# A change to a kernel

A Trainium2 kernel in raw Bass for eight cores. Each change is traced through the code before it is run; then its result is given, and at the end why.

## The inputs

From the reference program:

~~~python
kernel_name = 'mk_seq_postln_d1_jaxref_2048_c16edf'
def setup_inputs(seed: int = 0):
    np.random.seed(seed)
    _w = jnp.asarray
    def _L0_attn_setup():
        import jax, jax.numpy as jnp
        import numpy as np
        N_HEAD = 16
        N_KV_HEAD = 4
        WINDOW = 256
        ROPE_BASE = 10000.0
        def _rotate_half(x):
            h = x.shape[-1] // 2
            return jnp.concatenate([-x[..., h:], x[..., :h]], axis=-1)
        def _rope_cos_sin(T, D):
            inv_freq = 1.0 / ROPE_BASE ** (jnp.arange(0, D, 2, dtype=jnp.float32) / D)
            t = jnp.arange(T, dtype=jnp.float32)
            freqs = t[:, None] * inv_freq[None, :]
            emb = jnp.concatenate([freqs, freqs], axis=-1)
            return (jnp.cos(emb)[None, None], jnp.sin(emb)[None, None])
        def _masks(T, w):
            tq = jnp.arange(T)
            tk = jnp.arange(T)
            causal = tk[None, :] <= tq[:, None]
            i_blk = tq // w * w
            k_start = jnp.maximum(0, i_blk - w // 2)
            upper = tq - (i_blk - k_start)
            local = (tk[None, :] >= k_start[:, None]) & (tk[None, :] <= upper[:, None])
            return (causal, local)
        key = jax.random.key(seed)
        k0, k1, k2, k3, k4 = jax.random.split(key, 5)
        B, T, C = (1, 2048, 2048)
        D = C // N_HEAD
        s = 0.02
        return {'x': jax.random.normal(k0, (B, T, C), dtype=jnp.float32), 'wq': jax.random.normal(k1, (C, N_HEAD * D), dtype=jnp.float32) * s, 'wk': jax.random.normal(k2, (C, N_KV_HEAD * D), dtype=jnp.float32) * s, 'wv': jax.random.normal(k3, (C, N_KV_HEAD * D), dtype=jnp.float32) * s, 'wo': jax.random.normal(k4, (C, C), dtype=jnp.float32) * s}
    _L0_attn_in = _L0_attn_setup()
    def _L0_ffn_setup():
        import jax, jax.numpy as jnp
        import numpy as np
        LN_EPS = 1e-05
        L2_EPS = 1e-12
        def _l2norm(v, axis):
            n = jnp.sqrt(jnp.sum(v * v, axis=axis, keepdims=True))
            return v / jnp.maximum(n, L2_EPS)
        key = jax.random.key(seed)
        ks = jax.random.split(key, 4)
        B, N, D, E, S, H = (8, 2048, 2048, 16, 128, 512)
        x = jax.random.normal(ks[0], (B, N, D), dtype=jnp.float32)
        mu = jax.random.normal(ks[1], (D, E, S), dtype=jnp.float32) / np.sqrt(D)
        W1 = jax.random.normal(ks[2], (E, D, H), dtype=jnp.float32) * np.sqrt(2.0 / D)
        W2 = jax.random.normal(ks[3], (E, H, D), dtype=jnp.float32) * np.sqrt(2.0 / (H + D))
        return {'x': x, 'gamma': jnp.ones((D,), jnp.float32), 'beta': jnp.zeros((D,), jnp.float32), 'mu': mu, 'scale': jnp.ones((1,), jnp.float32), 'W1': W1, 'b1': jnp.zeros((E, H), jnp.float32), 'W2': W2, 'b2': jnp.zeros((E, D), jnp.float32)}
    _L0_ffn_in = _L0_ffn_setup()
    _d = {
        "L0_attn_x": _L0_attn_in["x"],
        "L0_attn_wq": _L0_attn_in["wq"],
        "L0_attn_wk": _L0_attn_in["wk"],
        "L0_attn_wv": _L0_attn_in["wv"],
        "L0_attn_wo": _L0_attn_in["wo"],
        "L0_ffn_gamma": _L0_ffn_in["gamma"],
        "L0_ffn_beta": _L0_ffn_in["beta"],
        "L0_ffn_mu": _L0_ffn_in["mu"],
        "L0_ffn_scale": _L0_ffn_in["scale"],
        "L0_ffn_W1": _L0_ffn_in["W1"],
        "L0_ffn_b1": _L0_ffn_in["b1"],
        "L0_ffn_W2": _L0_ffn_in["W2"],
        "L0_ffn_b2": _L0_ffn_in["b2"],
    }
    _x0 = _d["L0_attn_x"]
    _d["L0_attn_x"] = jax.random.normal(jax.random.fold_in(jax.random.key(seed), 1), (16, 2048, 2048), dtype=_x0.dtype)
    del _x0
    return _d
~~~

## The kernel

This version passes the check below. Parts that the changes do not touch are left out, as marked.

~~~python
import numpy as np
import ml_dtypes
import contextlib
import concourse.bass as bass
import concourse.mybir as mybir
from concourse.bass_utils import run_bass_kernel_spmd
F32 = mybir.dt.float32
BF16 = mybir.dt.bfloat16
F16 = mybir.dt.float16
U8 = mybir.dt.uint8
AF = mybir.ActivationFunctionType
ALU = mybir.AluOpType
AX = mybir.AxisListType
BF = ml_dtypes.bfloat16
T = 2048
C = 2048
NH = 16
NKV = 4
NE = 16
HH = 512
NCH = 16
NELEM = 2
# ... lines 23 to 41 left out
        ident=np.eye(128, dtype=BF),
    )
class Prog:
    def __init__(self):
        self.queue = {e: [] for e in ENGINES}
        self.count = {}
        self.passed = {}
    def wait(self, eng, toks):
        for t in toks:
            if t is None:
                continue
            if isinstance(t, list):
                self.wait(eng, t)
                continue
            sem, val = t
            if self.passed.get((eng, sem), 0) < val:
                self.passed[eng, sem] = val
                self.queue[eng].append((None, sem, val))
    def op(self, eng, fn, *toks, sem=None, by=1):
        self.wait(eng, toks)
        if sem is None:
            self.queue[eng].append((fn, None, 0))
            return None
        self.count[sem] = self.count.get(sem, 0) + by
        self.queue[eng].append((fn, sem, by))
        return (sem, self.count[sem])
    def pe(self, fn, *toks, inc=False):
        return self.op("tensor", fn, *toks, sem="T" if inc else None)
    def act(self, fn, *toks):
        return self.op("scalar", fn, *toks, sem="S")
# ... lines 72 to 78 stand in the diff
    def last(self, eng):
        return (OWN[eng], self.count[OWN[eng]])
    def replay(self, name, e, sems):
        for fn, sem, n in self.queue[name]:
            if fn is None:
                e.wait_ge(sems[sem], n)
            else:
                inst = fn(e)
                if sem is not None:
                    inst.then_inc(sems[sem], n)
def build_program():
# ... lines 90 to 92 left out
    IN, MID = "ExternalInput", "Internal"
# ... lines 94 to 108 left out
    d_out = dram("out", [NELEM, T, C], F32, "ExternalOutput")
    d_x1 = dram("x1sp", [NELEM, T, C], F32, MID)
    d_xln = dram("xlnsp", [NELEM, T, C], BF16, MID)
    d_et = dram("etsp", [NCH, 128, 2048], BF16, MID)
# ... lines 113 to 117 left out
    with st:
# ... lines 119 to 121 left out
        def v(off, dtype, cols):
            esz = {F32: 4, BF16: 2, F16: 2}[dtype]
            assert off % 4 == 0 and off + cols * esz <= TOTAL, (off, cols)
            return AR[:, off:off + cols * esz].bitcast(dtype)
        WO, XT, RING, RP, QB = 0, 65536, 81920, 94208, 102400
        KT, VA, OT, LOC = 120832, 137216, 153856, 170240
        Y, XL, GAM, EB, CONST = 174336, 190720, 194816, 203008, 218880
# ... lines 129 to 131 left out
        cosv = v(RP, F16, 512)
        sinv = v(RP + 1024, F16, 512)
        qraw = [v(RP + 2048 + i * 2048, F32, 512) for i in range(2)]
        t1v = v(RP + 6144, BF16, 512)
        t2v = v(RP + 7168, BF16, 512)
        qb = [v(QB + i * 1024, BF16, 512) for i in range(18)]
        kT = [v(KT + i * 4096, BF16, 2048) for i in range(NKV)]
# ... lines 139 to 146 left out
        gamv = v(GAM, BF16, 2048)
        betv = v(GAM + 4096, BF16, 2048)
        mus = v(EB + 7936, BF16, 2048)
        musq = v(EB + 7936 + 4096, BF16, 1024)
        muinv = v(EB + 7936 + 6144, F32, 128)
        ident = v(CONST, BF16, 128)
# ... lines 153 to 160 stand in the diff
        pw = v(CONST + 1224, F32, 2)
        rs = v(CONST + 1232, F32, 2)
        nb = v(CONST + 1240, F32, 1)
        mhalf = v(CONST + 1244, F32, 2)
# ... lines 165 to 174 left out
        rtmp = v(CONST + 1984, F32, 16)
        mhalf16 = v(CONST + 2048, F32, 16)
        RE, RMU, RXL, MISC = 0, 65536, 131072, 196608
# ... lines 178 to 182 left out
        siT = [v(RMU + 40960 + i * 8192, BF16, 4096).rearrange("p (c s) -> p c s", c=16)
               for i in range(3)]
        rx = [v(RXL + n * 4096, BF16, 2048) for n in range(NCH)]
        xlnT = [v(212992, BF16, 2048), v(208896, BF16, 2048)]
        etst = v(204800, BF16, 2048)
        hv = [v(MISC + i * 1024, BF16, 512) for i in range(2)]
# ... lines 189 to 195 stand in the diff
        p = Prog()
        clock = [0]
        later = []
        def after(n, fn):
            later.append((clock[0] + n, len(later), fn))
        def tick():
            clock[0] += 1
            due = [x for x in later if x[0] <= clock[0]]
            later[:] = [x for x in later if x[0] > clock[0]]
            for _, _, fn in sorted(due, key=lambda x: x[:2]):
                fn()
# ... lines 207 to 219 left out
        p.wait("scalar", [t_const])
        p.wait("tensor", [t_const, tc0])
        p.wait("gpsimd", [t_const, tc0])
# ... lines 223 to 239 stand in the diff
        t_ring_pe = [None] * 4
        t_ring_st = [None] * 4
        t_cache = {}
        t_xT_pe = [None]
        t_rope = [None]
        t_t12 = [None]
        t_kT = {}
        t_v = {}
        t_q = {}
        t_q_pe = [None] * 18
        t_qraw = [None, None]
        rn_q = [0]
        q_made = set()
# ... lines 253 to 263 left out
        def load_slab(k):
# ... lines 265 to 267 left out
            if k < NSLAB:
                t = p.dma("gpsimd", f"D_ringc{i}", ring[i], d_qkv[s], t_ring_pe[i], t_ring_st[i])
                t_ring_st[i] = p.dma("sync", f"D_cst{i}", d_qkvc[s], ring[i], t)
                t_cache[s] = t_ring_st[i]
            else:
# ... lines 273 to 295 stand in the diff
            assert slab_seq[k] == s
            b = take_pr(hold=True)
# ... lines 298 to 307 left out
            held[0] = None
            load_slab(k + 4)
# ... lines 310 to 321 stand in the diff
            used[0] += 1
            assert slab_seq[k] == 4 + kv
# ... lines 324 to 335 left out
            t_ring_pe[k % 4] = tm
            held[0] = None
# ... lines 338 to 347 stand in the diff
        t_wo = [None]
        t_oT = {}
        t_oT_pe = [None, None]
        t_y_free = [None, None]
        t_gb = [None]
        t_xl_st = [None]
        t_xl = {}
        t_x1 = {}
        t_yx = {}
        def load_y(i, nt):
            el, n = i // 8, (i % 8) * 2 + nt
            t_yx[i, nt] = p.dma("sync", f"D_y{nt}", yv[nt], d_x[el, n * 128:(n + 1) * 128, :],
                                t_y_free[nt])
        def ln_stats(t_st, s6):
            t = p.dve(lambda e: e.bn_aggr(out=mv, in_=s6), t_st, t_norm[0])
            t = p.dve(lambda e: e.tensor_scalar(out=pw[:, 0:1], in0=mv[:, 1:2], scalar1=LN_EPS,
                                                scalar2=None, op0=ALU.add), t)
            t = p.dve(lambda e: e.reciprocal(out=tmp1, in_=pw[:, 0:1]), t)
            return p.dve(lambda e: e.tensor_scalar(out=pw[:, 1:2], in0=mv[:, 1:2], scalar1=tmp1,
                                                   scalar2=LN_EPS, op0=ALU.mult, op1=ALU.add), t)
        def ln_pow(t):
            return p.pool(lambda e: e.tensor_tensor(out=rs, in0=pw, in1=mhalf, op=ALU.pow), t)
        def ln_bias(t):
            return p.dve(lambda e: e.tensor_scalar(out=nb, in0=mv[:, 0:1], scalar1=rs[:, 0:1],
                                                   scalar2=-1.0, op0=ALU.mult, op1=ALU.mult), t)
        def out_item(i, nt, dg):
            b = take_pr(hold=True)
            tm = None
            for h in range(NH):
                tm = p.pe(lambda e, b=b, h=h, dg=dg, nt=nt, i=i: e.matmul(
                    out=pr[b], lhsT=oT[i % 2][:, nt, h, :],
                    rhs=wo[h][:, dg * 512:(dg + 1) * 512], start=h == 0, stop=h == NH - 1),
                    t_wo[0], t_oT[i, h // 2], pr_free[b], inc=h == NH - 1)
                if h % 4 == 3 and h < 15:
                    yield 1.05
            t_oT_pe[i % 2] = tm
            held[0] = None
# ... lines 385 to 391 stand in the diff
            yield 1.05
        def ln1(i, nt, t6):
            el, n = i // 8, (i % 8) * 2 + nt
            y = yv[nt]
            xl = xlb[nt]
            tok = {}
            tok["w"] = ln_stats(t6, st6)
            def power():
                tok["p"] = ln_pow(tok["w"])
            def bias():
                tok["b"] = ln_bias(tok["p"])
            def apply():
                tx = p.act(lambda e: e.activation(out=y, in_=y, func=AF.Identity, bias=nb,
                                                  scale=rs[:, 0:1]), tok["b"])
# ... lines 406 to 422 stand in the diff
                t_xl[el, n] = t_xl_st[0]
                t_y_free[nt] = [t_xl_st[0], tok["m"]]
# ... lines 425 to 434 stand in the diff
        t_eb_all = [None]
        t_os_pe = [None, None]
        def att_window(i):
            el, w = i // 8, i % 8
            G = i // 2
# ... lines 440 to 538 left out
            def turn(pair):
                b = take_pr()
                pb = pr[b].bitcast(BF16)
                src = osv[pair % 2]
                tm = None
                for x in range(4):
                    tm = p.pe(lambda e, pb=pb, src=src, x=x: e.transpose(
                        pb[:, x * 128:(x + 1) * 128], src[:, x * 128:(x + 1) * 128], ident),
                        t_blk[pair * 2, 0], t_blk[pair * 2, 1], t_blk[pair * 2 + 1, 0],
                        t_blk[pair * 2 + 1, 1], pr_free[b], inc=x == 3)
                t_os_pe[pair % 2] = tm
                ta = p.act(lambda e, pb=pb, pair=pair, i=i: e.activation(
# ... lines 551 to 557 stand in the diff
            c_p = [0.067 * (2 * w + 2), 0.067 * (2 * w + 4)]
            for h in range(NH + 1):
                if h < NH:
                    want_q(G, h)
# ... lines 562 to 590 left out
        def mu_item(e_):
            tok = {"tm": None}
            def square(hf):
                tok["q"] = p.dve(lambda e, hf=hf: e.tensor_tensor(
                    out=musq, in0=mus[:, hf * 1024:(hf + 1) * 1024],
                    in1=mus[:, hf * 1024:(hf + 1) * 1024], op=ALU.mult), t_mu_in[e_], tok["tm"])
            def add_up(hf):
                b = take_pr()
                tm = None
                for c in range(8):
                    tm = p.pe(lambda e, b=b, c=c: e.matmul(
                        out=pr[b][:, 0:128], lhsT=ones, rhs=musq[:, c * 128:(c + 1) * 128],
                        start=c == 0, stop=c == 7), tok["q"], pr_free[b], inc=c == 7)
                tok["tm"] = tm
                if hf == 0:
                    t = p.dve(lambda e, b=b: e.tensor_copy(out=muinv, in_=pr[b][:, 0:128]), tm)
                    tok["s"] = t
                else:
# ... lines 609 to 615 stand in the diff
                t = p.dve(lambda e: e.tensor_scalar(out=muinv, in0=muinv, scalar1=1e-12,
                                                    scalar2=None, op0=ALU.max), tok["s"])
                t = p.dve(lambda e: e.reciprocal(out=muinv, in_=muinv), t)
                tok["s"] = p.dve(lambda e: e.tensor_tensor(
                    out=mus.rearrange("p (c s) -> p c s", c=16),
                    in0=mus.rearrange("p (c s) -> p c s", c=16),
                    in1=muinv.unsqueeze(1).broadcast_to([128, 16, 128]), op=ALU.mult), t)
            def store():
                t_mu_st[0] = p.dma("sync", "D_must", d_muc[e_], mus, tok["s"])
# ... lines 625 to 635 stand in the diff
            load_xT(0, x)
            if x == 0:
# ... lines 638 to 642 left out
        for it in [qk_item(0, 0), qk_item(0, 1), qk_item(0, 2), qk_item(0, 3),
                   v_item(0, 0), v_item(0, 1), v_item(0, 2), v_item(0, 3),
                   q_item(0, 0), q_item(0, 1)]:
# ... lines 646 to 650 left out
        def precast(j):
            e_ = j // 2
            src, dst = ((d_w1, d_w1c), (d_w2, d_w2c))[j % 2]
            t_w12.append(p.dma("gpsimd", "D_pre", dst[e_], src[e_]))
# ... lines 655 to 661 stand in the diff
        def plain_items(i):
            G = i // 2
            out = [("o", i - 1, nt, dg) for nt in range(2) for dg in range(4)] if i else []
            if i == 0:
                yield from [("q", 0, h) for h in range(2, 16)]
            if i % 2 == 0 and G < 7:
# ... lines 668 to 670 left out
                kv = []
                if G != 3:
                    kv = [("k", G + 1, s) for s in range(4)] + [("v", G + 1, s) for s in range(4)]
# ... lines 674 to 681 left out
            elif G < 7:
# ... lines 683 to 686 left out
                    yield qs[n]
                if G < 6 and G != 3:
# ... lines 689 to 695 stand in the diff
        att = [None]
        proj = [None]
# ... lines 698 to 705 left out
        def step_proj():
            c = next(proj[0], None)
            if c is None:
                proj[0] = None
                return
            spent[1] += c
# ... lines 712 to 718 stand in the diff
                if kind == "q":
                    _, G, h = it
                    if G > 0 and h >= 2:
                        while (2 * G - 1, h - 2) not in s_made:
# ... lines 723 to 738 left out
                else:
                    for x in range(4):
                        load_xT(it[1], x)
                    load_cs(it[1])
        for i in range(16):
            w = i % 8
# ... lines 745 to 751 stand in the diff
                first = [qk_item(4, s) for s in range(4)] + [v_item(4, kv) for kv in range(4)]
                outs = [out_item(7, nt, dg) for nt in range(2) for dg in range(4)]
                for it in [x for two in zip(first, outs) for x in two]:
                    for _ in it:
# ... lines 756 to 774 left out
        t_att_end = [t_att[0], p.last("gpsimd"), p.last("scalar"), p.last("vector")]
        t_proj_end = [*t_ring_pe, t_rope[0], t_q[7, 15]]
        sl_tok = {}
        def load_mu_slab(j, *toks):
            sl_tok[j] = p.dma("sync", f"D_sl{j}", slab[j], d_muc[j], t_mu_all[j], *toks)
        rx_tok = {}
        def load_xln(el, n, *toks):
            rx_tok[n] = p.dma("sync", f"D_rx{n}", rx[n], d_xln[el, n * 128:(n + 1) * 128, :],
# ... lines 783 to 839 stand in the diff
                for c in range(NCH):
                    for s in range(2):
                        tm = p.pe(lambda e, pair=pair, s=s, c=c, xt=xt: e.matmul(
                            out=sc[pair][:, s * 512:(s + 1) * 512],
# ... lines 844 to 850 stand in the diff
                ta = p.act(lambda e, pair=pair, n=n, r=rn[el]: e.activation(
                    out=Eg[:, pair * 4:pair * 4 + 4, n, :],
                    in_=sc[pair].rearrange("p (g c) -> p g c", g=4), func=AF.Exp,
                    bias=negS, scale=r[:, n:n + 1], accum_out=rsp[:, n, pair:pair + 1]),
# ... lines 855 to 858 left out
            def turn_e(n, hf):
                pb = pr[hf].bitcast(BF16)
# ... lines 861 to 870 left out
                tr = p.dve(lambda e, hf=hf, n=n: e.tensor_reduce(
                    out=csp[:, n, hf * 8:hf * 8 + 8],
                    in_=etst[:, hf * 1024:(hf + 1) * 1024].rearrange("p (s q) -> p s q", s=8),
                    axis=AX.X, op=ALU.add), t)
                if hf == 1:
                    ts = p.dma("sync", "D_etst", d_et[n], etst, t)
# ... lines 877 to 891 stand in the diff
                if n:
                    turn_e(n - 1, 1)
            t_log_end = tl
# ... lines 895 to 902 stand in the diff
                src = d_w1c[e_, s] if s < 4 else d_w2c[e_, s - 4]
                w_tok[k] = p.dma("sync", f"D_sl{k % 10}", slab[k % 10], src, t_sl_pe[k % 10],
                                 t_w12_all)
            for k in range(10):
# ... lines 907 to 912 stand in the diff
                for s in range(2):
                    c = cp * 2 + s
                    for n in range(NCH):
                        tm = p.pe(lambda e, b=b, s=s, c=c, n=n, gp=gp: e.matmul(
                            out=ob[b][:, s * 256:(s + 1) * 256],
                            lhsT=rx[n][:, c * 128:(c + 1) * 128], rhs=Eg[:, gp, n, :],
                            start=n == 0, stop=n == NCH - 1),
                            t_e[n, gp // 4], rx_tok[n], ob_free[b], inc=s == 1 and n == NCH - 1)
                t = p.act(lambda e, b=b, gp=gp, cp=cp: e.activation(
                    out=siT[gp % 3][:, cp * 2:cp * 2 + 2, :],
                    in_=ob[b].rearrange("p (c s) -> p c s", c=2), func=AF.Copy),
# ... lines 924 to 932 stand in the diff
            def load_b2(e_):
                t_b2[e_] = p.dma("sync", f"D_b2{e_ % 2}", b2v[e_ % 2],
                                 d_b2[e_:e_ + 1, :].partition_broadcast(128), t_b2_free[e_ % 2])
            t_h = {}
# ... lines 937 to 943 stand in the diff
            so = [sc[1][:, 0:512], sc[1][:, 512:1024], pr[0], pr[1]]
            so_free = [sc_free[1], sc_free[1], pr_free[0], pr_free[1]]
            t_csi = [None]
            t_so = {}
            def w1(e_):
# ... lines 949 to 971 stand in the diff
                    tm = p.pe(lambda e, c=c, e_=e_: e.transpose(
                        hpT[:, c * 128:(c + 1) * 128], hv[e_ % 2][:, c * 128:(c + 1) * 128], ident),
                        t_h[e_], hpT_free[0], inc=c == 3)
                t_hv_free[e_ % 2] = tm
                t = None
                for c in range(4):
                    t = p.act(lambda e, c=c, e_=e_: e.activation(
                        out=hT[e_ % 2][:, c * 128:(c + 1) * 128],
                        in_=hpT[:, c * 128:(c + 1) * 128], func=AF.Gelu,
                        bias=b1v[:, e_ * 4 + c:e_ * 4 + c + 1]), tm, t_hT_free[e_ % 2])
                hpT_free[0] = t
                t_hT[e_] = t
# ... lines 984 to 990 stand in the diff
                            rhs=slab[k % 10][:, dg * 512:(dg + 1) * 512],
                            start=c == 0, stop=c == 3),
                            t_hT[e_], w_tok[k], so_free[dg], inc=dg == 3)
                    t_sl_pe[k % 10] = tm
                    load_w(k + 10)
                t_hT_free[e_ % 2] = tm
                t = None
                for dg in range(4):
                    t = p.dve(lambda e, dg=dg, e_=e_: e.tensor_tensor(
                        out=sout[e_][:, dg * 512:(dg + 1) * 512], in0=so[dg],
# ... lines 1001 to 1008 stand in the diff
                if cp == 0:
                    turn_e(NCH - 1, 0)
                if cp == 1:
# ... lines 1012 to 1015 left out
                    t = p.dve(lambda e: e.tensor_tensor(
                        out=rtmp, in0=rsp[:, :, 0:1].rearrange("p n k -> p (n k)"),
                        in1=rsp[:, :, 1:2].rearrange("p n k -> p (n k)"), op=ALU.add),
                        t_e[NCH - 1, 1])
                    t_rsi = p.dve(lambda e: e.reciprocal(out=rsi, in_=rtmp), t)
                    so_free[2], so_free[3] = pr_free[0], pr_free[1]
# ... lines 1022 to 1072 stand in the diff
                    for s in range(NE):
                        tm = p.pe(lambda e, q=q, dg=dg, s=s, n=n: e.matmul(
                            out=q[dg], lhsT=rx[n][:, s * 128:(s + 1) * 128],
# ... lines 1076 to 1079 left out
                    tv = p.dve(lambda e, q=q, dg=dg, n=n, y=ysl: e.scalar_tensor_tensor(
# ... lines 1081 to 1083 left out
                    t6 = p.dve(lambda e, y=ysl, dg=dg, s6=(st6, st6b)[n % 2]: e.bn_stats(
                        out=s6[:, dg * 6:(dg + 1) * 6], in_=y), tv, t_s6[n % 2])
                    tick()
                after(1, lambda n=n, t6=t6: ln2(n, t6))
                if el == 0:
# ... lines 1089 to 1102 stand in the diff
        sems = {s: E(nc.semaphore(s)) for s in sorted(p.count)}
        block = E(nc.Block())
        @block.sync
        def _(e):
            p.replay("sync", e, sems)
        @block.tensor
        def _(e):
            p.replay("tensor", e, sems)
        @block.scalar
        def _(e):
            p.replay("scalar", e, sems)
        @block.vector
        def _(e):
# ... lines 1116 to 1127 left out
    w1 = f32("L0_ffn_W1").reshape(NE, 4, 4, 128, HH).transpose(0, 1, 3, 2, 4)
# ... lines 1129 to 1138 left out
        scale=np.ascontiguousarray(f32("L0_ffn_scale").reshape(1, 1)),
# ... lines 1140 to 1147 left out
    for core in range(8):
# ... lines 1149 to 1156 left out
~~~

## The check

Each version is built for the chip and then run in the instruction-level simulator with its race detector on. The run must end, and the outputs must be finite and agree with the reference within bounds. A version can fail by a data race, a semaphore race, a deadlock, NaN or inf, wrong values, a read of memory that it has not written, or a refusal by the build. The simulator fills memory that was never written with NaN and refuses most reads of bytes that still belong to an earlier tile. The race detector takes semaphore waits and drains, with what follows from them, as order. Queue order serves between TensorE's matmuls and transposes, except in the row-tile case below; on another engine it does not order a compute instruction's write after an earlier compute instruction's read, whatever the distance. It also counts as data races, when nothing orders them, two engines on one PSUM bank and 32-partition quadrant, reads included; two matmuls from different row tiles of one tiling mode into one bank and quadrant; and two Pool instructions in which different Q7 cores both read or both write the same 16 partitions, the cores being counted from each operand's start partition. A wait on an engine's compute instruction covers its earlier compute instructions. Most reads of SBUF or PSUM bytes last written under another tensor's name are refused, padding included.

## Change 1, to the kernel above

~~~diff
--- before.py
+++ after.py
@@ -72,7 +72,8 @@
     def dve(self, fn, *toks):
         return self.op("vector", fn, *toks, sem="V")
     def pool(self, fn, *toks):
-        return self.op("gpsimd", fn, *toks, sem="G")
+        before = self.last("gpsimd") if "G" in self.count else None
+        return self.op("gpsimd", fn, *toks, before, sem="G")
     def dma(self, eng, sem, out, in_, *toks):
         return self.op(eng, lambda e, o=out, i=in_: e.dma_start(out=o, in_=i), *toks,
                        sem=sem, by=16)
@@ -153,8 +154,7 @@
         tri = v(CONST + 256, BF16, 128)
         tri2 = tri.unsqueeze(1).broadcast_to([128, 2, 128])
         b1v = v(CONST + 512, F32, 64)
-        mv2 = [v(CONST + 768 + i * 128, F32, 32).rearrange("p (n k) -> p n k", k=2)
-               for i in range(2)]
+        ss = [v(CONST + 768 + i * 128, F32, 16) for i in range(2)]
         st6 = v(CONST + 1024, F32, 24)
         st6b = v(CONST + 1120, F32, 24)
         mv = v(CONST + 1216, F32, 2)
@@ -189,7 +189,7 @@
         hT = [v(MISC + 2048 + i * 1024, BF16, 512) for i in range(2)]
         b2v = [v(MISC + 4096 + i * 8192, F32, 2048) for i in range(2)]
         csp = v(217088, F32, 256).rearrange("p (n s) -> p n s", s=16)
-        y2 = [v(MISC + i * 8192, F32, 2048) for i in range(2)]
+        y2 = [v(o, F32, 2048) for o in (MISC, MISC + 8192, RMU + 57344)]
         sc = [E(nc.psum_tensor(f"sc{i}", [128, 1024], F32)).ap() for i in range(2)]
         ob = [E(nc.psum_tensor(f"ob{i}", [128, 512], F32)).ap() for i in range(2)]
         pr = [E(nc.psum_tensor(f"pr{i}", [128, 512], F32)).ap() for i in range(2)]
@@ -223,17 +223,17 @@
         pr_free = [None, None]
         sc_free = [None, None]
         ob_free = [None, None]
-        prn = [1]
+        recent = [1]
         held = [None]
         def take_pr(hold=False):
-            i = 1 - prn[0]
-            if i == held[0]:
-                i = 1 - i
-            prn[0] = i
+            i = 1 - (recent[0] if held[0] is None else held[0])
             if hold:
                 assert held[0] is None
                 held[0] = i
             return i
+        def give_pr(i, t):
+            pr_free[i] = t
+            recent[0] = i
         t_xq = [None] * 4
         t_cs = [None]
         t_slab = {}
@@ -273,23 +273,26 @@
                 t = p.dma("sync", f"D_ring{i}", ring[i], d_qkvc[s], t_ring_pe[i], t_ring_st[i],
                           t_cache[s])
             t_slab[k] = t
-        def rope(b, tm, dst, *toks):
+        def rope(b, tm, dst, done, *toks):
             i = rn_q[0] % 2
             rn_q[0] += 1
             ta = p.act(lambda e, b=b, i=i: e.activation(out=qraw[i], in_=pr[b], func=AF.Copy),
                        tm, t_qraw[i])
-            pr_free[b] = ta
-            p.dve(lambda e, i=i: e.tensor_tensor(out=t1v, in0=qraw[i], in1=cosv, op=ALU.mult),
-                  ta, t_cs[0], t_t12[0])
-            p.dve(lambda e, i=i: e.tensor_tensor(out=t2v[0:64, :], in0=qraw[i][64:128, :],
-                                                 in1=sinv[64:128, :], op=ALU.mult))
-            tv = p.dve(lambda e, i=i: e.tensor_tensor(out=t2v[64:128, :], in0=qraw[i][0:64, :],
-                                                      in1=sinv[0:64, :], op=ALU.mult))
-            t_qraw[i] = tv
-            t_rope[0] = tv
-            t_t12[0] = p.dve(lambda e, d=dst: e.tensor_tensor(out=d, in0=t1v, in1=t2v, op=ALU.add),
-                             tv, *toks)
-            return t_t12[0]
+            give_pr(b, ta)
+            t1 = p.dve(lambda e, i=i: e.tensor_tensor(out=t1v, in0=qraw[i], in1=cosv, op=ALU.mult),
+                       ta, t_cs[0], t_t12[0])
+            p.pool(lambda e, i=i: e.tensor_tensor(out=t2v[0:64, :], in0=qraw[i][64:128, :],
+                                                  in1=sinv[64:128, :], op=ALU.mult),
+                   ta, t_cs[0], t_t12[0])
+            t2 = p.pool(lambda e, i=i: e.tensor_tensor(out=t2v[64:128, :], in0=qraw[i][0:64, :],
+                                                       in1=sinv[0:64, :], op=ALU.mult))
+            t_qraw[i] = [t1, t2]
+            t_rope[0] = [t1, t2]
+            def total():
+                t_t12[0] = p.dve(lambda e: e.tensor_tensor(out=dst, in0=t1v, in1=t2v, op=ALU.add),
+                                 t1, t2, *toks)
+                done(t_t12[0])
+            after(2, total)
         def qk_item(G, s):
             k = used[0]
             used[0] += 1
@@ -310,12 +313,16 @@
             t_xT_pe[0] = tm
             g = G % 4
             if s < 4:
-                t_kT[G, s] = rope(b, tm, kT[s][:, g * 512:(g + 1) * 512], t_att[0])
+                def made(t):
+                    t_kT[G, s] = t
+                rope(b, tm, kT[s][:, g * 512:(g + 1) * 512], made, t_att[0])
             else:
                 h = s - 8
                 sl = (G * 16 + h) % 18
-                t_q[G, h] = rope(b, tm, qb[sl], t_q_pe[sl])
-                q_made.add((G, h))
+                def made(t):
+                    t_q[G, h] = t
+                    q_made.add((G, h))
+                rope(b, tm, qb[sl], made, t_q_pe[sl])
             yield 1.05
         def v_item(G, kv):
             k = used[0]
@@ -338,10 +345,11 @@
             load_slab(k + 4)
             t_xT_pe[0] = tm
             g = G % 4
-            pr_free[b] = p.act(lambda e, b=b, g=g, kv=kv: e.activation(
+            t = p.act(lambda e, b=b, g=g, kv=kv: e.activation(
                 out=vaug[:, g * 4:g * 4 + 4, kv, 0:128],
                 in_=pr[b].rearrange("p (t d) -> p t d", t=4), func=AF.Copy), tm, t_att[0])
-            t_v[G, kv] = pr_free[b]
+            give_pr(b, t)
+            t_v[G, kv] = t
             yield 1.05
         def q_item(G, h):
             yield from qk_item(G, 8 + h)
@@ -385,7 +393,7 @@
             ysl = yv[nt][:, dg * 512:(dg + 1) * 512]
             tv = p.dve(lambda e, b=b, y=ysl: e.tensor_tensor(out=y, in0=pr[b], in1=y, op=ALU.add),
                        tm, t_yx[i, nt])
-            pr_free[b] = tv
+            give_pr(b, tv)
             t6 = p.dve(lambda e, y=ysl, dg=dg: e.bn_stats(out=st6[:, dg * 6:(dg + 1) * 6], in_=y), tv)
             if dg == 3:
                 after(1, lambda: ln1(i, nt, t6))
@@ -406,17 +414,17 @@
                 t_norm[0] = tx
                 t_x1[el, n] = p.dma("scalar", f"D_x1st{nt}", d_x1[el, n * 128:(n + 1) * 128, :],
                                     y, tx)
-            def second():
+            def second(hf):
+                sl = slice(hf * 1024, hf * 1024 + 1024)
                 tg = p.dve(lambda e: e.scalar_tensor_tensor(
-                    out=xl, in0=y, scalar=rs[:, 1:2], in1=gamv, op0=ALU.mult, op1=ALU.mult),
-                    t_norm[0], t_x1[el, n], t_gb[0])
-                tok["x"] = p.dve(lambda e: e.tensor_tensor(out=xl, in0=xl, in1=betv, op=ALU.add), tg)
+                    out=xl[:, sl], in0=y[:, sl], scalar=rs[:, 1:2], in1=gamv[:, sl],
+                    op0=ALU.mult, op1=ALU.mult), t_norm[0], t_x1[el, n], t_gb[0], tok.get("x"))
+                tok["x"] = p.dve(lambda e: e.tensor_tensor(out=xl[:, sl], in0=xl[:, sl],
+                                                           in1=betv[:, sl], op=ALU.add), tg)
             def stats():
-                t = None
-                for k in range(4):
-                    t = p.dve(lambda e, k=k: e.bn_stats(out=st6b[:, k * 6:(k + 1) * 6],
-                                                        in_=xl[:, k * 512:(k + 1) * 512]), tok["x"])
-                t_mv2[el] = tok["m"] = p.dve(lambda e: e.bn_aggr(out=mv2[el][:, n, :], in_=st6b), t)
+                t_ss[el] = tok["m"] = p.act(lambda e: e.activation(
+                    out=y[:, 1024:2048].bitcast(BF16), in_=xl, func=AF.Square,
+                    accum_out=ss[el][:, n:n + 1]), tok["x"])
             def store():
                 t_xl_st[0] = p.dma("sync", "D_xlst", d_xln[el, n * 128:(n + 1) * 128, :], xl,
                                    tok["x"])
@@ -425,10 +433,10 @@
             def reload():
                 if i < 15:
                     load_y(i + 1, nt)
-            for n_, fn in ((1, power), (2, bias), (3, apply), (13, second), (15, stats),
-                           (20, store), (30, reload)):
+            for n_, fn in ((1, power), (2, bias), (3, apply), (13, lambda: second(0)),
+                           (15, lambda: second(1)), (18, stats), (21, store), (30, reload)):
                 after(n_, fn)
-        t_mv2 = [None, None]
+        t_ss = [None, None]
         t_norm = [None]
         t_att = [None]
         t_E_pe = [None, None]
@@ -551,7 +559,7 @@
                     out=oT[i % 2][:, :, pair * 2:pair * 2 + 2, :],
                     in_=pb[:, 0:512].rearrange("p (a h d) -> p a h d", a=2, h=2), func=AF.Copy),
                     tm, t_oT_pe[i % 2])
-                pr_free[b] = ta
+                give_pr(b, ta)
                 t_oT[i, pair] = ta
             t_blk = {}
             c_s = [0.131 * 4 if x < nch - 1 else 0.131 * (ncol - 1024 * x) / 256 for x in range(nch)]
@@ -609,7 +617,7 @@
                     t = p.dve(lambda e, b=b: e.tensor_tensor(out=muinv, in0=pr[b][:, 0:128],
                                                              in1=muinv, op=ALU.add), tm, tok["s"])
                     tok["s"] = t
-                pr_free[b] = t
+                give_pr(b, t)
             def root():
                 tok["s"] = p.act(lambda e: e.activation(out=muinv, in_=muinv, func=AF.Sqrt), tok["s"])
             def scale():
@@ -625,11 +633,11 @@
                 t_mu_all[e_] = t_mu_st[0]
                 mu_left[0] -= 1
             def more():
-                if e_ + 1 < NE and e_ != 7:
+                if e_ + 1 < NE and e_ != 8:
                     load_mu(e_ + 1)
-            for n_, fn in ((1, lambda: square(0)), (4, lambda: add_up(0)), (5, lambda: square(1)),
-                           (8, lambda: add_up(1)), (9, root), (11, scale), (15, store),
-                           (20, more)):
+            for n_, fn in ((1, lambda: square(0)), (6, lambda: add_up(0)), (7, lambda: square(1)),
+                           (13, lambda: add_up(1)), (17, root), (21, scale), (27, store),
+                           (34, more)):
                 after(n_, fn)
         t_mu_all = {}
         for x in range(4):
@@ -655,7 +663,7 @@
         def items_of(i):
             mus_ = [("m", e_) for e_ in MU_AT.get(i, [])]
             for n, it in enumerate(plain_items(i)):
-                if mus_ and n and n % 6 == 0:
+                if mus_ and n % 7 == 3:
                     yield mus_.pop(0)
                 yield it
             assert not mus_
@@ -689,7 +697,7 @@
                     yield ("x", G + 2)
             else:
                 yield from out
-        MU_AT = {1: [0, 1, 2], 2: [3, 4], 3: [5, 6, 7], 8: [8], 9: [9, 10, 11], 10: [12, 13], 11: [14, 15]}
+        MU_AT = {1: [0, 1, 2], 2: [3, 4, 5], 3: [6, 7, 8], 8: [9], 9: [10, 11, 12], 10: [13, 14, 15]}
         pre_at = {i: [] for i in range(16)}
         for j in range(32):
             pre_at[2 + j * 12 // 32].append(j)
@@ -712,7 +720,10 @@
             tick()
         def want_q(G, h):
             while (G, h) not in q_made:
-                step_proj()
+                if proj[0] is None:
+                    tick()
+                else:
+                    step_proj()
         def proj_stream(i):
             for it in items_of(i):
                 kind = it[0]
@@ -745,7 +756,7 @@
             c_att = 16 * (0.131 * (2 * w + 1.5) + 0.067 * (4 * w + 6) + 0.15)
             n_it = len(list(items_of(i)))
             c_proj = 4.2 * n_it * (1.5 if i == 15 else 1.0)
-            if i in MU_AT and MU_AT[i][0] in (0, 8):
+            if i in MU_AT and MU_AT[i][0] in (0, 9):
                 load_mu(MU_AT[i][0])
             pre = list(pre_at[i])
             if i == 8:
@@ -783,57 +794,58 @@
                               t_xl[el, n], *toks)
         def make_rn(el):
             r = rn[el]
-            m = mv2[el][:, :, 0:1].rearrange("p n k -> p (n k)")
-            s = mv2[el][:, :, 1:2].rearrange("p n k -> p (n k)")
-            t = p.dve(lambda e: e.tensor_tensor(out=rtmp, in0=m, in1=m, op=ALU.mult), t_mv2[el])
-            t = p.dve(lambda e: e.tensor_tensor(out=rtmp, in0=rtmp, in1=s, op=ALU.add), t)
-            t = p.dve(lambda e: e.tensor_scalar(out=rtmp, in0=rtmp, scalar1=2048.0, scalar2=1e-24,
-                                                op0=ALU.mult, op1=ALU.max), t)
+            t = p.dve(lambda e: e.tensor_scalar(out=rtmp, in0=ss[el], scalar1=1e-24, scalar2=None,
+                                                op0=ALU.max), t_ss[el])
             t = p.pool(lambda e: e.tensor_tensor(out=r, in0=rtmp, in1=mhalf16, op=ALU.pow), t)
             return p.dve(lambda e: e.tensor_scalar(out=r, in0=r, scalar1=scol, scalar2=None,
                                                    op0=ALU.mult), t)
         for j in range(9):
             load_mu_slab(j, t_proj_end)
+        load_xln(0, 0, t_att_end)
         for j in range(9, 16):
             load_mu_slab(j, t_att_end)
-        for n in range(5):
+        for n in range(1, 5):
             load_xln(0, n, t_att_end)
         t_rn = {0: make_rn(0)}
-        for it in [out_item(15, nt, dg) for nt in range(2) for dg in range(4)]:
-            for _ in it:
-                tick()
+        t_xT_free = [t_att_end, t_att_end]
+        t_xT2 = {}
+        def turn_x(el, n, hf):
+            pb = ob[hf].bitcast(BF16)
+            tm = None
+            for c in range(8):
+                o = (hf * 8 + c) * 128
+                tm = p.pe(lambda e, pb=pb, c=c, o=o, src=rx[n]: e.transpose(
+                    pb[:, c * 128:(c + 1) * 128], src[:, o:o + 128], ident),
+                    rx_tok[n], ob_free[hf], inc=c == 7)
+            t = p.dve(lambda e, pb=pb, n=n, hf=hf: e.tensor_copy(
+                out=xlnT[n % 2][:, hf * 1024:(hf + 1) * 1024], in_=pb), tm, t_xT_free[n % 2])
+            ob_free[hf] = t
+            t_xT2.setdefault((el, n), []).append(t)
+        for nt in range(2):
+            for dg in range(4):
+                for _ in out_item(15, nt, dg):
+                    tick()
+            if nt == 0:
+                turn_x(0, 0, 0)
+                turn_x(0, 0, 1)
+        t_out_pe = p.last("tensor")
         flush()
-        t_a_end = [p.last("tensor"), t_xl_st[0], t_x1[1, 14], t_x1[1, 15], t_mv2[1],
+        t_a_end = [t_out_pe, t_xl_st[0], t_x1[1, 14], t_x1[1, 15], t_ss[1],
                    p.last("scalar"), p.last("vector"), p.last("gpsimd")]
         t_rn[1] = make_rn(1)
-        for n in range(5, NCH):
+        for n in range(5, 10):
+            load_xln(0, n, t_out_pe)
+        for n in range(10, NCH):
             load_xln(0, n, t_a_end)
         t_w12_all = t_w12[-1]
-        t_xT_free = [t_att_end, t_att_end]
         t_etst = [t_att_end]
-        t_E_free = [t_a_end]
+        t_E_free = [t_out_pe]
         t_misc = [t_a_end]
-        t_rx_pe = {}
-        t_y2 = [t_a_end, t_a_end]
+        t_y2 = [t_a_end] * 3
         t_out = []
         for el in range(NELEM):
-            t_xT2 = {}
             t_e = {}
             t_et_st = {}
-            def turn_x(n, hf):
-                src = rx[n]
-                b = hf
-                pb = ob[b].bitcast(BF16)
-                tm = None
-                for c in range(8):
-                    o = (hf * 8 + c) * 128
-                    tm = p.pe(lambda e, pb=pb, c=c, o=o, src=src: e.transpose(
-                        pb[:, c * 128:(c + 1) * 128], src[:, o:o + 128], ident),
-                        rx_tok[n], ob_free[b], inc=c == 7)
-                t = p.dve(lambda e, pb=pb, n=n, hf=hf: e.tensor_copy(
-                    out=xlnT[n % 2][:, hf * 1024:(hf + 1) * 1024], in_=pb), tm, t_xT_free[n % 2])
-                ob_free[b] = t
-                t_xT2.setdefault(n, []).append(t)
             def logits(n, pair):
                 xt = xlnT[n % 2]
                 tm = None
@@ -844,7 +856,7 @@
                             lhsT=xt[:, c * 128:(c + 1) * 128],
                             rhs=mu_pair[pair][:, s * 4:s * 4 + 4, c, :],
                             start=c == 0, stop=c == NCH - 1),
-                            t_xT2[n], [sl_tok[pair * 8 + s * 4 + k] for k in range(4)],
+                            t_xT2[el, n], [sl_tok[pair * 8 + s * 4 + k] for k in range(4)],
                             sc_free[pair], inc=c == NCH - 1 and s == 1)
                 if pair == 1:
                     t_xT_free[n % 2] = tm
@@ -877,15 +889,13 @@
                     t_etst[0] = [ts, tr]
                     t_et_st[n] = ts
                 return tr
-            turn_x(0, 0)
-            turn_x(0, 1)
             tr = None
             for n in range(NCH):
                 if n + 1 < NCH:
-                    turn_x(n + 1, 0)
+                    turn_x(el, n + 1, 0)
                 logits(n, 0)
                 if n + 1 < NCH:
-                    turn_x(n + 1, 1)
+                    turn_x(el, n + 1, 1)
                 if n:
                     turn_e(n - 1, 0)
                 tl = logits(n, 1)
@@ -895,8 +905,13 @@
             tr_a = None
             t_sl_pe = {j: t_log_end for j in range(16)}
             w_tok = {}
-            order = [(e_, s) for e_ in range(NE) for s in range(8)]
+            order = [(e_, s) for e_ in range(NE - 2) for s in range(8)]
+            order += [(e_, s) for h in (0, 4) for e_ in (NE - 2, NE - 1) for s in range(h, h + 4)]
+            place = {x: k for k, x in enumerate(order)}
             def load_w(k):
+                if k == len(order):
+                    for n in range(NCH):
+                        rx_tok[n] = p.dma("sync", f"D_rx{n}", rx[n], d_et[n], t_disp[0], t_et_st[n])
                 if k >= len(order):
                     return
                 e_, s = order[k]
@@ -907,6 +922,7 @@
                 load_w(k)
             t_si_free = [t_log_end] * 3
             t_si = {}
+            t_disp = [None]
             def disp(gp, cp):
                 b = cp % 2
                 tm = None
@@ -924,9 +940,7 @@
                     tm, t_si_free[gp % 3])
                 ob_free[b] = t
                 t_si[gp] = t
-                if gp == 7 and cp == 7:
-                    for n in range(NCH):
-                        rx_tok[n] = p.dma("sync", f"D_rx{n}", rx[n], d_et[n], tm, t_et_st[n])
+                t_disp[0] = tm
                 return tm
             t_b2 = {}
             t_b2_free = [[t_misc[0], t_etst[0], t_xT_free[0], t_xT_free[1]]] * 2
@@ -937,7 +951,7 @@
             t_hv_free = [t_misc[0], t_misc[0]]
             t_hT_free = [t_misc[0], t_misc[0]]
             t_hT = {}
-            hp = sc[0][:, 0:512]
+            hps = [sc[0][:, 0:512], ob[0]]
             hpT = sc[0][:, 512:1024].bitcast(BF16)
             hp_free = [sc_free[0]]
             hpT_free = [sc_free[0]]
@@ -949,23 +963,28 @@
                 gp, x = e_ // 2, e_ % 2
                 tm = None
                 for q in range(4):
-                    k = e_ * 8 + q
+                    k = place[e_, q]
                     for a in range(4):
                         c = q * 4 + a
                         tm = p.pe(lambda e, c=c, a=a, gp=gp, x=x, k=k: e.matmul(
-                            out=hp, lhsT=siT[gp % 3][:, c, x * 128:(x + 1) * 128],
+                            out=hps[e_ == 15], lhsT=siT[gp % 3][:, c, x * 128:(x + 1) * 128],
                             rhs=slab[k % 10][:, a * 512:(a + 1) * 512],
                             start=c == 0, stop=c == NCH - 1),
-                            t_si[gp], w_tok[k], hp_free[0], inc=a == 3)
+                            t_si[gp], w_tok[k], hp_free[0] if e_ < 15 else ob_free[0], inc=a == 3)
                     t_sl_pe[k % 10] = tm
                     load_w(k + 10)
                 if x == 1:
                     t_si_free[gp % 3] = tm
-                t = p.act(lambda e, e_=e_: e.activation(out=hv[e_ % 2], in_=hp, func=AF.Copy,
+                t = p.act(lambda e, e_=e_: e.activation(out=hv[e_ % 2], in_=hps[e_ == 15], func=AF.Copy,
                                                         scale=csi[:, e_:e_ + 1]),
                           tm, t_csi[0], t_hv_free[e_ % 2])
-                hp_free[0] = t
+                if e_ < 15:
+                    hp_free[0] = t
+                else:
+                    ob_free[0] = t
                 t_h[e_] = t
+                if 0 < e_ < NE - 1:
+                    load_b2(e_ + 1)
             def turn_h(e_):
                 tm = None
                 for c in range(4):
@@ -984,7 +1003,7 @@
             def w2(e_):
                 tm = None
                 for c in range(4):
-                    k = e_ * 8 + 4 + c
+                    k = place[e_, 4 + c]
                     for dg in range(4):
                         tm = p.pe(lambda e, c=c, dg=dg, k=k, e_=e_: e.matmul(
                             out=so[dg], lhsT=hT[e_ % 2][:, c * 128:(c + 1) * 128],
@@ -1001,8 +1020,6 @@
                         in1=b2v[e_ % 2][:, dg * 512:(dg + 1) * 512], op=ALU.add), tm, t_b2[e_])
                     so_free[dg] = t
                 t_b2_free[e_ % 2] = t
-                if e_ + 2 < NE:
-                    load_b2(e_ + 2)
                 t_so[e_] = t
             for cp in range(8):
                 disp(0, cp)
@@ -1022,51 +1039,71 @@
                     t_b2_free = [[t_misc[0], t_etst[0], t_xT_free[0], t_xT_free[1]]] * 2
                     load_b2(0)
                     load_b2(1)
-            for gp in range(8):
-                nxt = list(range(8)) if gp < 7 else []
-                for x in range(2):
-                    e_ = gp * 2 + x
-                    w1(e_)
-                    for cp in nxt[x * 4:x * 4 + 1]:
-                        disp(gp + 1, cp)
-                    turn_h(e_)
-                    for cp in nxt[x * 4 + 1:x * 4 + 2]:
-                        disp(gp + 1, cp)
-                    w2(e_)
-                    for cp in nxt[x * 4 + 2:x * 4 + 4]:
-                        disp(gp + 1, cp)
+            for gp in range(7):
+                a, b = gp * 2, gp * 2 + 1
+                w1(a)
+                disp(gp + 1, 0)
+                turn_h(a)
+                disp(gp + 1, 1)
+                w2(a)
+                disp(gp + 1, 2)
+                disp(gp + 1, 3)
+                w1(b)
+                disp(gp + 1, 4)
+                turn_h(b)
+                for cp in range(5, 8):
+                    disp(gp + 1, cp)
+                w2(b)
+            w1(14)
+            w1(15)
+            turn_h(14)
+            w2(14)
+            turn_h(15)
+            w2(15)
             t_ffn = p.last("tensor")
             if el == 0:
-                for j in range(16):
+                for j in range(14):
                     load_mu_slab(j, t_ffn)
             grp = [[sc[0][:, 0:512], sc[0][:, 512:1024], ob[0], ob[1]], so]
             grp_free = [[[hp_free[0], hpT_free[0]], [hp_free[0], hpT_free[0]], ob_free[0], ob_free[1]], so_free]
-            t_y2 = [[t_so[14], t_so[15], t_ffn], [t_so[14], t_so[15], t_ffn]]
+            t_y2 = [[t_so[14], t_so[15], t_ffn]] * 3
             t_yx2 = {}
             def load_y2(n):
-                t_yx2[n] = p.dma("sync", f"D_y{n % 2}", y2[n % 2],
-                                 d_x1[el, n * 128:(n + 1) * 128, :], t_x1[el, n], t_y2[n % 2])
-            load_y2(0)
-            load_y2(1)
+                t_yx2[n] = p.dma("sync", f"D_y{n % 3}", y2[n % 3],
+                                 d_x1[el, n * 128:(n + 1) * 128, :], t_x1[el, n], t_y2[n % 3])
+            for n in range(3):
+                load_y2(n)
             def ln2(n, t6):
-                y = y2[n % 2]
-                tp = ln_pow(ln_stats(t6, (st6, st6b)[n % 2]))
-                t_s6[n % 2] = tp
+                y = y2[n % 3]
+                tok = {}
+                tok["w"] = ln_stats(t6, (st6, st6b)[n % 2])
+                tok["p"] = ln_pow(tok["w"])
+                t_s6[n % 2] = tok["p"]
                 def fin():
-                    tb = ln_bias(tp)
+                    tb = ln_bias(tok["p"])
                     tx = p.act(lambda e: e.activation(out=y, in_=y, func=AF.Identity, bias=nb,
                                                       scale=rs[:, 0:1]), tb)
                     t_norm[0] = tx
-                    ts = p.dma("scalar", f"D_out{n % 2}", d_out[el, n * 128:(n + 1) * 128, :], y, tx)
-                    t_y2[n % 2] = ts
+                    ts = p.dma("scalar", f"D_out{n % 3}", d_out[el, n * 128:(n + 1) * 128, :], y, tx)
+                    t_y2[n % 3] = ts
                     t_out.append(ts)
-                    if n + 2 < NCH:
-                        load_y2(n + 2)
+                def more():
+                    if n + 3 < NCH:
+                        load_y2(n + 3)
+                    elif n == 14 and el == 0:
+                        load_mu_slab(14, t_y2[2])
+                        load_mu_slab(15, t_y2[2])
                 after(1, fin)
+                after(3, more)
             t_s6 = [None, None]
             for n in range(NCH):
                 q = grp[n % 2]
-                y = y2[n % 2]
+                y = y2[n % 3]
+                if el == 0 and n == NCH - 1:
+                    ob_free[:] = [grp_free[0][2], grp_free[0][3]]
+                    t_xT_free = [t_so[15], [t_so[15], t_y2[1]]]
+                    turn_x(1, 0, 0)
+                    turn_x(1, 0, 1)
                 t6 = None
                 for dg in range(4):
                     tm = None
@@ -1089,14 +1126,11 @@
                     load_xln(1, n, tm)
             flush()
             t_E_free = [tm]
-            t_misc = [[t_out[-1], t_out[-2], p.last("scalar"), p.last("vector")]]
-            sc_free = [grp_free[0][0], grp_free[0][1]]
+            t_misc = [[*t_out[-3:], p.last("scalar"), p.last("vector")]]
             sc_free = [[grp_free[0][0], grp_free[0][1]], [grp_free[1][0], grp_free[1][1]]]
-            ob_free = [grp_free[0][2], grp_free[0][3]]
             pr_free = [grp_free[1][2], grp_free[1][3]]
-            t_xT_free = [t_misc[0], t_misc[0]]
-            t_etst = [t_misc[0]]
-        p.wait("scalar", t_out[-2:])
+            t_etst = [t_y2[1]]
+        p.wait("scalar", t_out[-3:])
         for s in sorted(p.count):
             if s.startswith("D_"):
                 p.wait("sync", [(s, p.count[s])])
~~~

### Trace

1. The hunks in order.
   - `pool` waits on the last G count.
   - `mv2` becomes `ss`, and `y2` gets a third buffer at RMU+57344.
   - `take_pr` and `give_pr` use `recent`.
   - `rope` moves two products to Pool and defers the sum by 2 ticks.
   - `ln1` splits `second` and replaces bn_stats by an ACT Square.
   - The mu steps move to ticks 1, 6, 7, 13, 17, 21, 27, 34, with a new MU_AT and spacing.
   - `want_q` may tick.
   - `make_rn` uses `ss`.
   - `turn_x` for tile 0 moves into out_item(15), and rx[5..9] and Eg wait on `t_out_pe`.
   - The slab order of experts 14 and 15, `hps`, and the b2 loads change.
   - The last phase is triple buffered, and tile 0 of element 1 is turned early.

2. Pool chain. `before = self.last("gpsimd")` takes the count before the new increment, so instruction N waits for N-1. No self-wait arises, and every Pool pair is ordered. That also covers the rule on different Q7 cores. Both products read SBUF with equal input starts (64/64, then 0/0), which is legal for Pool.

3. PSUM choice. With an item holding bank 0, a turn takes 1. With nothing held it takes the bank not last given. Each matmul still waits `pr_free[b]`. Each `held[0] = None` is followed by `give_pr` before a yield. A wrong choice would cost time only.

4. Rope. Could the next rope overwrite t1v before the deferred sum is queued? The first rope is followed by one yield. The next item yields after its quarters, about 3 more ticks, before its own rope. `after(2, total)` has fired by then, so `t_t12[0]` is the right token. ACT's overwrite of qraw[i] waits `[t1, t2]`, and t2 covers the first Pool product. The list is legal in `wait`. The last sum reads RP bytes, and slabs 0..8 (65536 to 102400) wait `t_q[7,15]`, which is that sum's token.

5. Captured tokens. `t_q_pe[sl]` is read at the rope call. Slot (16G+h)%18 was last held by (G-1, h-2), and the stream holds back q items until `(2 * G - 1, h - 2)` is in `s_made`, so the token is current. For kT, group G+1 writes columns that current windows do not read. Group 4 is made outside the windows.

6. `want_q`: when the stream ends, step_proj returns without a tick. The new branch ticks until `made` fires, so the loop ends.

7. ln1. Does Square damage y? It writes y[:,1024:2048] as 2048 bf16, exactly 4096 bytes. It waits `tok["x"]`, the second half's add. That DVE chain waited `t_x1` (the DMA reading y) and `t_norm`. `t_y_free` is set by store at 21, after stats at 18, and contains `tok["m"]`. The next load of y waits on it, and the next write of xl follows DVE's wait on that load.

8. rs: `second(1)` comes at ln1+15, and the next ln1 is at least 16 ticks later. ln_pow waits that ln1's DVE token, which covers second(1). The read is closed before the overwrite.

9. `ss`: each n has its own column, and all 16 are written before `make_rn`, which waits `t_ss[el]`, the increment of ACT's last Square for that element. Offsets 768..832 and 896..960 stay below st6 at 1024. The sum of squares equals the old 2048·(mean²+var).

10. mu. `more` fires at 34, while mu items sit 7 items apart. At about 4 yields per item that is 28 ticks, so could `square(0)` of e+1 read `t_mu_in` before `load_mu(e+1)`? The branch of proj_stream for "m", the inner yields of q/k items, and the uses of `mu_left` other than `mu_left[0] -= 1` are left out. A hold in that branch would close this, but none is printed. The question stays open. The counts themselves are 9 then 7 slabs, with loads of 0 and 9 at windows 1 and 8, and `e_ != 8` agrees. An even window needs n=17; the old limit of two mus fits 18 items (8 out, 8 k/v, 2 q), so `assert not mus_` plausibly holds.

11. Early turn of tile 0. rx[0] is loaded after `t_att_end` and its D_rx0 token is waited by PE. xlnT[0] (212992..217088) lies in the EB area, also behind t_att_end. ob banks are guarded by `ob_free`. Sync's earlier waits concern finished projections and attention, so no cycle forms.

12. rx[5..9] cover 151552..172032: VA's end, OT, and 1792 bytes of LOC. `t_out_pe` covers oT reads. LOC's users are left out. If xlb[1] lived there this would race with ln1(15,1). The printed lines do not show it. Eg takes 0..65536, which is wo, read last by out_item(15); `t_out_pe` closes that.

13. Expert order. Positions 112..127 are (14,0-3), (15,0-3), (14,4-7), (15,4-7). Calls w1(14), w1(15), w2(14), w2(15) consume in that order. `load_w(128)` occurs once, at k=118 in w1(15). All disp calls are emitted, and `t_disp[0]` covers every rx read. hps[1] is ob[0], last read by ACT after disp(7,6), and `ob_free[0]` is waited. hv[1] and hT[1] were released by turn_h(13) and w2(13).

14. b2: load_b2(e+1) in w1(e) follows w2(e-1), which set the slot's free token. For e=14 that is w2(13). b2 15 is loaded once, in w1(14).

15. Third y2: bytes 122880..131072 are siT[2] and slabs 14 and 15. siT[2] is last read in w1(11), and the load waits `t_ffn`. y2[2] holds n=2,5,8,11,14. Slabs 14 and 15 load in `more` of n=14 with `t_y2[2]`, set by `fin` two ticks before. They precede element 1's logits in program order. D_y2 and D_out2 come from `p.count`, and each sem's loads are chained through t_y2.

16. Turn at n=15. xlnT[0] overlaps only b2v[1], whose last reader is `t_so[15]`. xlnT[1] overlaps y2[1], last used by n=13. ln2(13) fires at tick 1 of n=14 and fin at tick 2, so `t_y2[1]` is store 13. The ob banks were drained by n=14, whose tokens are copied into `ob_free`. n=15 uses sc[1] and pr. rx[0] was reloaded at n=0. etst lies inside y2[1], so `t_etst = [t_y2[1]]` is enough.

17. Weighing. No printed line gives a certain fault. The riskiest new access is y2[2] over slabs 14 and 15, closed by `load_mu_slab(14, t_y2[2])`. Two points rest on unseen lines: the mu spacing (a build-time failure or unordered read if unguarded) and LOC under rx[9] (a race if it holds xlb[1]). The forecast is a pass, with doubt from those two.

Verdict before the run: it passes the check (chance of passing: 66 in 100).

### Result

The version passed the check. It also gave the right result on a Trainium2 chip.

## Why change 1 passed

A near version failed with a data race:

~~~text
RaceCondition: Serialization hazard (Pool instruction with Q7 core 0 reading SBUF partitions 64-79 then Pool instruction with Q7 core 4 reading SBUF partitions 64-79): the earlier instruction is Pool instruction #33 and engine Pool is only synchronized with Pool instructions through #31 when the current instruction issues; two Q7 cores both reading, or both writing, the same 16 SBUF partitions at the same time can corrupt data and hang the Pool engine (seen on trn2 hardware). Make the Pool engine wait for the earlier instruction's completion before it issues the current one.
Earlier instruction:
[cut]
~~~

From that version to this one:

~~~diff
--- before.py
+++ after.py
@@ -73,5 +73,6 @@
         return self.op("vector", fn, *toks, sem="V")
     def pool(self, fn, *toks):
-        return self.op("gpsimd", fn, *toks, sem="G")
+        before = self.last("gpsimd") if "G" in self.count else None
+        return self.op("gpsimd", fn, *toks, before, sem="G")
     def dma(self, eng, sem, out, in_, *toks):
         return self.op(eng, lambda e, o=out, i=in_: e.dma_start(out=o, in_=i), *toks,
~~~

The easiest place to break is `rope`, which now puts two half-width products on Pool. The first reads `qraw[i][64:128, :]`. Cores are counted from the operand's start, so core 0 reads partitions 64-79. A full-width Pool instruction starting at 0, such as the `ALU.pow` in `ln_pow`, gives those partitions to core 4.

The near version lacks only the self-wait in `pool`. Its message names this pattern: core 0, then core 4, both reading 64-79. Instruction #33 was unfinished for the checker, because Pool was synchronized only through #31. #33 is likely a rope's first product. The later instruction is cut from the message and is likely a start-0 operation over more than 64 partitions. A rope's two products alone do not make this pair, since they read 64-127 and then 0-63.

`before = self.last("gpsimd") if "G" in self.count else None` makes each later Pool compute instruction wait for the preceding one. The rule comes from the message and the stated check. The Trainium skill's GPSIMD reference adds that consecutive Pool instructions are no barrier between the cores. In the kernel before the change both products stood on the Vector engine, so `rope` gave Pool no start-64 reads. This version also gave the right result on the chip; the near version on the chip is not run.

The trace in hindsight. The forecast was right. Step 2 decided it: it gives the input starts as 64/64, then 0/0, and shows that instruction N waits for N-1. It did not name the full-width partner that makes the wait necessary.

Step 5 is false where it says the slot "was last held by (G-1, h-2)" for every h. For h of 0 or 1, eighteen places back is (G-2, h+14), and the gate tests only `h >= 2`.

Step 3's "A wrong choice would cost time only" is false for a held bank. `pr_free[b]` is not renewed until `give_pr`, so a turn or mu step that took the held bank would write into the item's open accumulation. The code is safe because `take_pr` never returns the held bank.

Step 4's "about 3 more ticks", step 10's spacing and step 12's LOC rest on left-out lines. Step 5's claim about kT columns is also a guess. The pass settles that the mu spacing neither failed the build nor raced in this program, and that rx[9] over LOC drew no race; where xlb[1] lies stays unprinted.

To carry over. When work moved to Pool uses operands starting at a partition other than 0, compare the core-to-partition map with that of nearby Pool instructions for reads and for writes, and look for a completion wait between any two whose cores differ on the same 16 partitions.
